# A change to a kernel

A Trainium2 kernel in raw Bass. Each change is traced through the code before it is run; then its result is given, and at the end why.

## The inputs

From the reference program:

~~~python
kernel_name = 'mk_vit_tower_d4_tok_img768_r4_b3973d'
~~~

The reference program's inputs, by name, type and shape:

~~~text
x: float32 [16, 3, 96, 96]
L0_tok_W: float32 [192, 768]
L0_tok_b: float32 [192]
L0_tok_pos: float32 [1, 36, 192]
L0_attn_W_attn: float32 [192, 576]
L0_attn_b_attn: float32 [576]
L0_attn_W_proj: float32 [192, 192]
L0_attn_b_proj: float32 [192]
L0_ffn_router_w: float32 [192, 8]
L0_ffn_router_b: float32 [8]
L0_ffn_w1: float32 [8, 192, 512]
L0_ffn_w2: float32 [8, 192, 512]
L0_ffn_w3: float32 [8, 512, 192]
L1_attn_qkv_w: float32 [576, 192]
L1_attn_proj_w: float32 [192, 192]
L1_attn_proj_b: float32 [192]
L1_ffn_qkv_w: float32 [192, 2304]
L1_ffn_qkv_b: float32 [2304]
L1_ffn_q_norm_w: float32 [64]
L1_ffn_q_norm_b: float32 [64]
L1_ffn_k_norm_w: float32 [64]
L1_ffn_k_norm_b: float32 [64]
L1_ffn_wg_w: float32 [192, 10]
L1_ffn_wg0_w: float32 [192, 2]
L1_ffn_wg1_w: float32 [192, 2]
L1_ffn_proj_w: float32 [768, 192]
L1_ffn_proj_b: float32 [192]
L2_attn_gamma: float32 [192]
L2_attn_beta: float32 [192]
L2_attn_w_qkv: float32 [192, 2304]
L2_attn_w_out: float32 [768, 192]
L2_attn_b_out: float32 [192]
L2_ffn_w_router: float32 [8, 192]
L2_ffn_expert_bias: float32 [8]
L2_ffn_Wg: float32 [8, 384, 192]
L2_ffn_Wu: float32 [8, 384, 192]
L2_ffn_Wd: float32 [8, 192, 384]
L2_ffn_sg: float32 [384, 192]
L2_ffn_su: float32 [384, 192]
L2_ffn_sd: float32 [192, 384]
L3_attn_Wq: float32 [192, 192]
L3_attn_bq: float32 [192]
L3_attn_Wk: float32 [192, 192]
L3_attn_bk: float32 [192]
L3_attn_Wv: float32 [192, 192]
L3_attn_bv: float32 [192]
L3_attn_Wo: float32 [192, 192]
L3_attn_bo: float32 [192]
L3_ffn_router_w: float32 [16, 192]
L3_ffn_w1: float32 [192, 3072]
L3_ffn_w2: float32 [3072, 192]
~~~

## The kernel

This version passes the check below. Parts that the changes do not touch are left out, as marked.

~~~python
from contextlib import ExitStack
import numpy as np
import concourse.bass as bass
from concourse import mybir
ALU = mybir.AluOpType
ACT = mybir.ActivationFunctionType
F32 = mybir.dt.float32
BF16 = mybir.dt.bfloat16
X = mybir.AxisListType.X
B, N, C = 16, 36, 192
NC_ = 2
CR = (128, C - 128)
CB = (CR[0], CR[1] + 1)
TP = 96
NG = B * N // TP
TAU = 3
HB = 8
HN = HB * N
NB = N // TAU
TOKF = 768 // 128
VW = 64
EPS = 1e-5
FEPS = float(np.finfo(np.float32).eps)
class Attn:
    def __init__(self, name, heads_of_group, dim, slot, stride, token_major, rope=False, qk_norm=False,
                 mask=None, gated=False, double_ln=False):
        self.name, self.hg, self.dim, self.slot, self.stride = name, heads_of_group, dim, slot, stride
        self.ng = 12 // heads_of_group
        self.fq = heads_of_group * dim
        self.fv = heads_of_group * slot
        self.rows = heads_of_group * stride
        self.tm, self.rope, self.qk_norm = token_major, rope, qk_norm
        self.mask, self.gated, self.double_ln = mask, gated, double_ln
        self.v0 = self.ng * 2 * self.fq
        self.width = self.v0 + self.ng * self.fv
# ... lines 36 to 42 stand in the diff
        return u % self.ng, u // self.ng
class Moe:
    def __init__(self, name, slots, chunks, up, act, experts, topk, owner, lag):
        self.name, self.slots, self.chunks, self.up, self.act = name, slots, chunks, up, act
        self.experts, self.topk, self.owner, self.lag = experts, topk, owner, lag
        self.gated = {"l0f": 7, "l2f": 11, "l3f": 17}[name]
        self.rings = 1 if name == "l0f" else 2
        self.bank = 0 if up else 2
        self.per = chunks * 2
        self.units = slots * self.per
# ... lines 53 to 73 left out
        u, before = self.at(i), self.at(i - 1) if i else 0
        return i == 0 or (self.expert(u), self.unit(u)[1]) != (self.expert(before), self.unit(before)[1])
A0 = Attn("l0a", 3, 16, 32, N, True, rope=True, mask="causal")
# ... lines 77 to 79 left out
ATTNS = [A0, A1, A2, A3]
# ... lines 81 to 84 left out
MOES = [M0, M2, M3]
A0.then, A1.then, A2.then, A3.then = M0, None, M2, M3
UNIT0 = {a.name: sum(x.units for x in ATTNS[:i]) for i, a in enumerate(ATTNS)}
TM0 = {A0.name: 0, A1.name: A0.units}
# ... lines 89 to 94 left out
RING = 2
PARTS = 9
# ... lines 97 to 100 left out
PADDED = [A0, A1, A3]
# ... lines 102 to 106 left out
CONSTS = ["ident", "posb", "bias0", "mh", "rope", "masks", "bias", "gb", "qn", "ebias", "wr0", "wr1", "wr2", "wr3", "sel"]
# ... lines 108 to 126 left out
def bass_vit_tower(nc, t, out):
    with ExitStack() as ctx:
# ... lines 129 to 132 left out
        PS = ctx.enter_context(nc.psum_tensor("PS", [128, 8, 512], F32))
        PSF = PS[:, :, :].rearrange("p b n -> p (b n)")
# ... lines 135 to 139 left out
        H = sb("H", [TP, NG, C])
        XN = sb("XN", [TP, NG, 256])
        XT = sb("XT", [128, NC_, B * N])
        ACC = sb("ACC", [128, NG, C])
# ... lines 144 to 152 left out
        cst = sb("cst", [128, 128])
        mh = sb("mh", [128, 6])
        nhalf = sb("nhalf", [128, 16])
        tri = sb("tri", [128, 16, 16])
        rope = sb("rope", [TP, 2, TAU, 96])
# ... lines 158 to 161 left out
        qn = sb("qn", [128, 4])
        qs = sb("qs", [128, 4])
# ... lines 164 to 173 left out
        RD = [sb(f"RD{r}", [128, 4 * C]) for r in range(RING)]
        ACCB = MIX[0:TP, 4 * HN:4 * HN + NG * C // 2].bitcast(BF16).rearrange("p (g f) -> p g f", g=NG)
        SG = [MIX[:, r * HN:(r + 1) * HN] for r in range(2)]
        T2 = ACC[0:TP, 0:4, :].rearrange("p g f -> p (g f)")
        sm = sb("sm", [128, 4, HB])
        ssq = sb("ssq", [TP, 3, 12])
# ... lines 180 to 191 left out
        DW = [sb("DW0", [128, 4, 2 * C], F32R)]
# ... lines 193 to 195 left out
        with ExitStack() as place:
            def sb1(name, shape, dt=F32):
                return place.enter_context(nc.sbuf_tensor(name, shape, dt))
            QB = [sb1(f"QB{r}", [128, HB, 128]) for r in range(2)]
            KS = [sb1(f"KS{r}", [128, HN]) for r in range(2)]
            VS = sb1("VS", [128, HB, 768])
            ES = [sb1(f"ES{r}", [128, HN]) for r in range(2)]
            PN = [sb1(f"PN{r}", [128, HB, VW]) for r in range(2)]
            PT = [sb1(f"PT{r}", [128, 512]) for r in range(2)]
            TX = [sb1(f"TX{r}", [TP, TAU * 256]) for r in range(2)]
# ... lines 206 to 211 left out
        def weight(m, e, j):
            if m is M2:
                flat = wqkv["l1f"][:, :, :].rearrange("p c f -> p (c f)")
            elif e < 6:
# ... lines 216 to 219 left out
        def picks(m, e):
            c = e if m.experts == 8 else 8 + e
            return selr[:, c:c + 1].to_broadcast([128, 128])
# ... lines 223 to 226 left out
        WL.append(sb("WL1", [128, NC_, WG_], F32R))
        DW.append(sb("DW1", [128, 4, 2 * C], F32R))
        AH = [sb(f"AH{r}", [128, HN], F32R) for r in range(PARTS)]
        AL = [sb(f"AL{r}", [128, HN], F32R) for r in range(PARTS)]
        S = {n: sem(n) for n in (
            "in_first", "in_const", "gu_in0", "gu_in1", "dn_in0", "dn_in1", "out_written", "h_out",
# ... lines 233 to 239 stand in the diff
            "g_ready", "sg_ready", "a_ready", "am_ready", "ah_hi", "ah_lo", "w3_done",
            "gu_hi", "gu_lo", "dn_hi", "dn_lo",
            "comb_made", "ct_ready", "ct_sb", "cb_ready", "cb_sb0", "cb_sb1", "f_sb", "ysum_ready",
            "grid_ready", "grid_sb", "grid_s", "grid_e", "grid_o", "grid_turned", "grid_osb",
            "dve_step", "pool_step",
        )}
# ... lines 246 to 252 left out
        FIRST = CONSTS.index("bias0") + 1
        consts = [(dst[tuple(slice(None) for _ in dst.shape)], t[n]) for dst, n in zip(
            [cst, posb, bias[:, 0, :], mh, rope, masks, bias[:, 1:, :], gb, qn, ebias, *wr, sel], CONSTS)]
        def xt_copy(copy, c, j, grid):
            k, cols = CR[c], slice(HN * j, HN * (j + 1))
            if grid:
                for tau in range(TAU):
                    o = XT[0:k, c, cols].rearrange("k (s b m t) -> k t b s m", s=3, b=HB, t=TAU)[:, tau]
                    i = PS[0:k, 4 + 2 * j + c, tau * TP:(tau + 1) * TP].rearrange("k (b s m) -> k b s m", b=HB, s=3)
# ... lines 262 to 268 left out
        def xv_half(c, j, rows):
            return XV[0:rows, c, :].rearrange("k (b n) -> k b n", b=B)[:, HB * j:HB * (j + 1), 0:N]
        def grid_product(j):
            qkv = GQ.rearrange("p (j k f) -> p j k f", j=2, k=3)
            prod = OT[0:TP, 0:9 * C] if j == 0 else VS[0:TP, :, :].rearrange("p i f -> p (i f)")[:, 0:9 * C]
            return (prod, qkv[:, j, :, 0:C].unsqueeze(2).to_broadcast([TP, 3, 3, C]),
                    qkv[:, j, :, C:2 * C].unsqueeze(1).to_broadcast([TP, 3, 3, C]))
        def q_views(a, u, h):
            q = QB[u % 2][0:a.fq, :, h * a.stride:h * a.stride + N]
            if a.tm:
                return (q.rearrange("f b (n t) -> f b n t", t=TAU),
                        PS[0:a.fq, 0, 0:HN].rearrange("f (t b n) -> f b n t", t=TAU, b=HB))
            return q, PS[0:a.fq, 0, 0:HN].rearrange("f (b n) -> f b n", b=HB)
        block = ctx.enter_context(nc.Block())
        def tile(ap2, j, tau, width=TP):
            return ap2[:, HN * j + tau:HN * (j + 1):TAU]
        @block.sync
        def _(sp):
# ... lines 287 to 289 left out
            def qkv(a):
                for c in range(NC_):
                    sp.dma_start(wqkv[a.name][0:CB[c], c, :], t[f"wqkv_{a.name}_{c}"]).then_inc(in_att[a.name], 16)
# ... lines 293 to 315 left out
            for c in range(NC_):
                sp.dma_start(wg[0:CB[c], c, :], t[f"wg_{c}"]).then_inc(in_att["grid"], 16)
# ... lines 318 to 327 left out
            for hh in range(2):
                for par in range(2):
                    sp.dma_start(GH[N * hh:N * (hh + 1), par], GP[VW * par:VW * par + N, hh]).then_inc(S["gates_in"], 16)
            sp.wait_ge(S["v_ready"], V0["l2a"])
            sp.wait_ge(S["tm_ready"], TM0["l1f"] + A1.units)
# ... lines 333 to 349 left out
        def _(pe):
            mm, tr = nc.tensor.matmul, nc.tensor.transpose
# ... lines 352 to 369 left out
            def router(i, e, stage, j):
                wait_xt(stage, j)
                if j == 0:
                    pe.wait_ge(S["x_split"], 2 * MOES.index(STAGES[stage][1]) + 1)
# ... lines 374 to 379 left out
            def moe(m, stage):
                u0, mi = MU0[m.name], MOES.index(m)
# ... lines 382 to 426 left out
                def down(i):
                    u = m.at(i)
                    s, j, ch = m.unit(u)
                    I = u0 + i
# ... lines 431 to 436 left out
                    W, hi, lo = DW[s % RING][:, ch], AH[I % PARTS][:, :], AL[I % PARTS][:, :]
# ... lines 438 to 443 left out
                    mm(FB(j, 1), both, lo, start=False, stop=final).then_inc(S["w3_done"], 1)
                def by_tokens(j):
                    f1, f2 = summed(m, j, 0), summed(m, j, 1)
# ... lines 447 to 475 left out
            def attention(a, stage):
                u0 = UNIT0[a.name]
                W, P2 = wqkv[a.name], wp[a.name]
                def gate_logits():
                    wait_xv(a, 1)
                    for i in range(HB):
                        for c in range(NC_):
                            last = mm(PS[:, 0, i * GRP:(i + 1) * GRP], XV[0:CB[c], c, 2 * i * VW:2 * (i + 1) * VW],
                                      wr[1][0:CB[c], c, :], start=(c == 0), stop=(c == NC_ - 1))
                    last.then_inc(S["logits"], 1)
                def token_major(u):
                    g, j = a.unit(u)
                    if u >= 1:
                        if a.qk_norm:
                            pe.wait_ge(S["tm_taken"], u)
                        else:
                            pe.wait_ge(S["tm_done"], TM0[a.name] + u)
                    if g == 0:
                        wait_xt(stage, j)
                    for tau in range(TAU):
                        for c in range(NC_):
                            last = mm(PSF[0:TP, 1024 + tau * 2 * a.fq:1024 + (tau + 1) * 2 * a.fq],
                                      tile(XT[0:CB[c], c, 0:B * N], j, tau),
                                      W[0:CB[c], c, g * 2 * a.fq:(g + 1) * 2 * a.fq],
                                      start=(c == 0), stop=(c == NC_ - 1))
                    last.then_inc(S["tm_ready"], 1)
                def qk(u):
                    g, j = a.unit(u)
                    U = u0 + u
                    if a.tm:
                        pe.wait_ge(S["tm_done"], TM0[a.name] + u + 1)
                    if a.gated and u == 0:
                        pe.wait_ge(S["r_shift"], 2)
# ... lines 509 to 523 stand in the diff
                                last = tr(PS[0:a.fq, k, tau * TP:(tau + 1) * TP],
                                          TX[u % 2][:, (2 * tau + k) * a.fq:(2 * tau + k + 1) * a.fq],
                                          cst[0:TP, 0:TP])
                        else:
                            for c in range(NC_):
                                off = (2 * g + k) * a.fq
                                last = mm(PS[0:a.fq, k, 0:HN].rearrange("f (b n) -> f b n", b=HB), W[0:CB[c], c, off:off + a.fq],
                                          xv_half(c, j, CB[c]), start=(c == 0), stop=(c == NC_ - 1))
                    last.then_inc(S["qk_ready"], 1)
                def values(j, p):
                    pair, part = 4 * j + p // a.vparts, p % a.vparts
                    wait_xv(a, j)
                    if p >= 2:
                        pe.wait_ge(S["v_sb"], V0[a.name] + j * a.vpieces + p - 1)
                    for c in range(NC_):
                        last = mm(PS[:, 4 + 2 * j + p % 2, 0:384], XV[0:CB[c], c, 2 * pair * VW:2 * (pair + 1) * VW],
                                  W[0:CB[c], c, a.v0 + 384 * part:a.v0 + 384 * (part + 1)],
                                  start=(c == 0), stop=(c == NC_ - 1))
                    last.then_inc(S["v_ready"], 1)
                def scores(u):
# ... lines 544 to 551 stand in the diff
                        pe.wait_ge(S["s_taken"], U)
                    for i in range(HB // 2 if a.paired else 0):
                        last = mm(PS[0:a.rows, 5, 2 * i * N:2 * (i + 1) * N], QB[u % 2][0:VW + a.fq, i, 0:a.rows],
                                  KS[u % 2][0:VW + a.fq, 2 * i * N:2 * (i + 1) * N], start=True, stop=True)
                    for b in range(0 if a.paired else HB):
                        last = mm(PS[0:a.rows, 5, b * N:(b + 1) * N], QB[u % 2][0:a.fq, b, 0:a.rows],
                                  KS[u % 2][0:a.fq, b * N:(b + 1) * N], start=True, stop=True)
                    last.then_inc(S["s_ready"], 1)
                def turn_probs(u):
                    U = u0 + u
# ... lines 562 to 564 left out
                    for i in range(HB // 2):
                        last = tr(PS[:, 4, i * 128:i * 128 + a.rows], PN[u % 2][0:a.rows, 2 * i:2 * i + 2, :],
                                  cst[0:a.rows, 0:a.rows])
                    last.then_inc(S["pt_ready"], 1)
                def mix(u):
                    U = u0 + u
                    pe.wait_ge(S["pt_sb"], U + 1)
                    if u == 0:
                        pe.wait_ge(S["v_sb"], V0[a.name] + 2 * a.vpieces)
# ... lines 574 to 576 left out
                    for b in range(HB):
                        i, r = b // 2, VW * (b % 2)
                        for h in range(a.hg):
                            last = mm(OB[a.slot * h:a.slot * (h + 1), b % 2, i * N:(i + 1) * N],
# ... lines 581 to 584 left out
                def output(tiles, groups):
                    for t6 in tiles:
                        for g in groups:
                            last = mm(Y(t6), tile(OT[0:a.fv, g * B * N:(g + 1) * B * N], t6 // TAU, t6 % TAU), P2[:, g, :],
# ... lines 589 to 592 left out
                pe.wait_ge(S["in_const"], 16 * (len(consts) - FIRST))
                if a.gated:
                    pe.wait_ge(S["centred"], 1)
                for i in range(a.units + lag + 4):
# ... lines 597 to 615 left out
                    if i == a.first_out:
                        pe.wait_ge(S["o_sb"], u0 + a.ng)
                        if a.qk_norm:
                            pe.wait_ge(S["tm_taken"], a.units)
                        elif a.tm:
                            pe.wait_ge(S["tm_done"], TM0[a.name] + a.units)
                        output(range(TAU), range(a.ng)).then_inc(S["y_ready"], 1)
                    late = i - lag - a.units
                    if late == 2:
                        pe.wait_ge(S["o_sb"], u0 + a.units - 2)
# ... lines 626 to 628 left out
                pe.wait_ge(S["s_taken"], u0 + a.units)
                turn(stage + 1, 0)
                pe.wait_ge(S["o_sb"], u0 + a.units)
# ... lines 632 to 675 left out
            pe.wait_ge(S["in_first"], 16 * FIRST)
# ... lines 677 to 685 left out
        def _(act):
            activation = nc.scalar.activation
            def evac_xt(k, kind, a, j):
# ... lines 689 to 695 left out
                if kind == "attn":
                    copy(xv_half(0, j, 128).rearrange("k b (m t) -> k t b m", t=TAU),
                         PS[:, 4 + 2 * j, 0:HN].rearrange("k (t b m) -> k t b m", t=TAU, b=HB)).then_inc(S["xv0_ready"], 1)
# ... lines 699 to 710 left out
            def up_high(m, s, part):
# ... lines 712 to 716 left out
                activation(WH[r][:, part, 0:m.width], RG[r][:, part, 0:m.width], ACT.Copy).then_inc(S["gu_hi"], 1)
            def down_high(m, s):
# ... lines 719 to 722 left out
                activation(DW[r][:, 0:m.chunks, 0:C], RD[r][:, 0:m.chunks * C].rearrange("p (k f) -> p k f", f=C),
                           ACT.Copy).then_inc(S["dn_hi"], 1)
            def moe(m, k):
                u0, mi = MU0[m.name], MOES.index(m)
                def gate(u):
# ... lines 728 to 733 left out
                    else:
                        if u >= 12 * m.rings:
                            act.wait_ge(S["ah_lo"], u0 + m.place(u - 12 * m.rings) + 1)
                        activation(af(m, u), PS[:, m.bank + u % 2, 0:HN], m.act).then_inc(S["a_ready"], 1)
                def high(i):
# ... lines 739 to 741 left out
                    else:
                        act.wait_ge(S["a_ready"], u0 + u + 1)
                    if I >= PARTS:
                        act.wait_ge(S["w3_done"], I - PARTS + 1)
                    activation(AH[I % PARTS][:, :], af(m, u), ACT.Copy).then_inc(S["ah_hi"], 1)
                def weights_turned():
                    act.wait_ge(S["ct_ready"], mi + 1)
                    e2 = 2 * m.experts
                    activation(CT[0:e2, :].rearrange("p (j n) -> p j n", j=2), PS[0:e2, 4:7:2, 0:HN],
                               ACT.Copy).then_inc(S["ct_sb"], 1)
                def spread(e):
                    act.wait_ge(S["cb_ready"], 16 * mi + 2 * e + 1)
                    activation(weight(m, e, 0), PS[:, 6, 0:HN], ACT.Copy).then_inc(cb_sb[0], 1)
# ... lines 755 to 778 left out
                for j in range(2):
                    act.wait_ge(S["w3_done"], u0 + m.half_end(j))
                    for part in range(2):
                        activation(summed(m, j, part), FB(j, part), ACT.Copy).then_inc(S["f_sb"], 1)
            def router_tanh(i, w):
                act.wait_ge(S["r_shift"], i + 1)
                activation(rl[0:TP, 1, 0:w], rl[0:TP, 0, 0:w], ACT.Tanh, scale=1.0 / 16).then_inc(S["r_tanh"], 1)
            def router_squares(i, w):
# ... lines 787 to 789 left out
                activation(x, x, ACT.Square, bias=nhalf[0:TP, 0:1]).then_inc(S["r_square"], 1)
                act.wait_ge(S["r_square"], n + 1)
                activation(x, x, ACT.Square, scale=4.0).then_inc(S["r_square"], 1)
# ... lines 793 to 797 left out
            def attention(a, stage):
                u0 = UNIT0[a.name]
                def keys(u):
                    U = u0 + u
                    act.wait_ge(S["qk_ready"], U + 1)
                    if U >= 2:
                        act.wait_ge(S["s_ready"], U - 1)
                    if a.tm:
                        o = KS[u % 2][0:a.fq, :].rearrange("f (p t) -> f t p", t=TAU)
                        i = PS[0:a.fq, 1, 0:HN].rearrange("f (t p) -> f t p", t=TAU)
                    else:
# ... lines 809 to 825 stand in the diff
                        activation(o, i, ACT.Copy).then_inc(S["k_sb"], 1)
                def queries(u):
                    U = u0 + u
                    if u == 0:
                        act.wait_ge(S["pads"], PADDED.index(a) + 1)
# ... lines 831 to 841 stand in the diff
                    o = 384 * (p % a.vparts)
                    activation(VS[:, 4 * j + p // a.vparts, o:o + 384], PS[:, 4 + 2 * j + p % 2, 0:384],
                               ACT.Copy).then_inc(S["v_sb"], 1)
                def exps(u):
                    U = u0 + u
# ... lines 847 to 849 left out
                def probs_turned(u):
                    U = u0 + u
# ... lines 852 to 855 left out
                    activation(view(PT[u % 2][:, :]), view(PS[:, 4, :]), ACT.Copy).then_inc(S["pt_sb"], 1)
                def outs(u):
                    U = u0 + u
# ... lines 859 to 861 left out
                    activation(OT[0:a.fv, o:o + HN].rearrange("f (i r n) -> f r i n", i=4, r=2),
                               OB[0:a.fv, :, :].rearrange("f r (i n) -> f r i n", i=4), ACT.Copy).then_inc(S["o_sb"], 1)
                def square(u):
                    n = u + 1
                    act.wait_ge(S["tm_ready"], TM0[a.name] + n)
                    if u >= 1:
                        act.wait_ge(S["tm_sum"], u)
                    activation(T2[:, :], PSF[0:TP, 1024:1024 + TAU * 256], ACT.Square).then_inc(S["tm_square"], 1)
                    act.wait_ge(S["qk_ready"], u0 + u - 1)
                    activation(TX[u % 2][:, :], PSF[0:TP, 1024:1024 + TAU * 256], ACT.Copy).then_inc(S["tm_taken"], 1)
                lag = 1 if a.tm else 0
                for i in range(a.units + lag + 4):
                    if a.qk_norm and i < a.units:
                        square(i)
                    if i == 0:
                        for p in range(a.vpieces):
# ... lines 878 to 880 left out
                            if a.gated and p == 7:
                                router_exp(1, HB * GRP, 128)
                    for p in pieces(a, i):
                        vals(1, p)
                    if 0 <= i - lag < a.units:
                        keys(i - lag)
                        if a.tm:
# ... lines 888 to 893 left out
                        outs(i - lag - 4)
                    if a.then and 4 <= i < 6:
                        up_high(a.then, 0, i - 4)
                    if a.then and i == 6:
                        down_high(a.then, 0)
# ... lines 899 to 908 stand in the diff
                e = sg1[:, 1, 0:108]
                activation(e, e, ACT.Exp, scale=0.25).then_inc(S["grid_e"], 1)
            def grid_attention(stage):
                for i in range(0, NG):
                    if i == 3:
                        evac_xt(stage, "grid", None, 1)
                    act.wait_ge(S["grid_ready"], i + 1)
                    activation(GQ[:, i * 576:(i + 1) * 576].rearrange("p (n w) -> p n w", n=2),
                               PS[0:TP, 2 * (i % 2):2 * (i % 2) + 2, 0:288], ACT.Copy).then_inc(S["grid_sb"], 1)
                    if i == NG - 2:
                        exponential(0)
                for j in range(2):
                    for g in range(TAU * j, TAU * (j + 1)):
                        act.wait_ge(S["grid_turned"], g + 1)
                        activation(GT[:, 3 * g * TP:3 * (g + 1) * TP], PS[0:64, 4 + g % 2, 0:3 * TP],
                                   ACT.Copy).then_inc(S["grid_osb"], 1)
                    if j == 0:
                        exponential(1)
            for n, (dst, src) in enumerate(consts):
                nc.scalar.dma_start(dst, src).then_inc(S["in_first" if n < FIRST else "in_const"], 16)
            y = 0
            for i, (kind, arg) in enumerate(STAGES):
                if kind == "moe":
                    moe(arg, i)
                    continue
                y += 1
                if arg is A3:
                    clear_pairs()
                evac_xt(i, kind, arg, 0)
                if kind == "attn":
                    act.wait_ge(S["in_const"], 16 * (len(consts) - FIRST))
                    attention(arg, i)
                    continue
                grid_attention(i)
        @block.vector
        def _(dve):
            V = nc.vector
            count = [0]
            def link(ins):
                count[0] += 1
                ins.then_inc(S["dve_step"], 1)
                dve.wait_ge(S["dve_step"], count[0])
            def statistics(n, src, j):
# ... lines 952 to 958 left out
                V.tensor_scalar(var[:, TAU * j:TAU * (j + 1)], mv[:, TAU * j:TAU * (j + 1), 1], EPS, None,
                                ALU.add).then_inc(S["ln_stats"], 1)
            def normalised(n, src, j):
                dve.wait_ge(S["ln_rstd"], n + 1)
                for g in range(TAU * j, TAU * (j + 1)):
                    last = V.tensor_scalar(XN[:, g, 0:C], src[:, g, 0:C], mv[:, g, 0:1], rstd[:, g:g + 1],
                                           ALU.subtract, ALU.mult)
                return last
            def evac_xt(k, kind, a, j):
                def copy(o, i):
                    if kind == "attn" and a.double_ln:
                        return V.tensor_scalar(o, i, gb[0:64, 1:2], gb[0:64, 3:4], ALU.mult, ALU.add)
# ... lines 971 to 973 left out
                if kind == "attn":
                    dve.wait_ge(S["xt1_ready"], 2 * k + j + 1)
                    V.tensor_copy(xv_half(1, j, CB[1]), XT[0:CB[1], 1, HN * j:HN * (j + 1)].rearrange("k (b n) -> k b n", b=HB)
                                  ).then_inc(S["xv1_ready"], 1)
            def layer_norm(k, j, parts=(0, 1, 2)):
# ... lines 979 to 986 left out
                        statistics(n, H, j)
                if double and 1 in parts:
                    link(normalised(n, H, j))
                n, src = (n + 1, XN) if double else (n, H)
                if 1 in parts:
# ... lines 992 to 1002 stand in the diff
                r = s % RING
                dve.wait_ge(S["gu_hi"], 2 * slot_index(m, s) + part + 1)
                V.tensor_tensor(WL[r][:, part, 0:m.width], RG[r][:, part, 0:m.width],
                                WH[r][:, part, 0:m.width].bitcast(F32), ALU.subtract).then_inc(S["gu_lo"], 1)
            def down_low(m, s):
                r = s % RING
                dve.wait_ge(S["dn_hi"], slot_index(m, s) + 1)
                raw, W = RD[r][:, 0:m.chunks * C].rearrange("p (k f) -> p k f", f=C), DW[r][:, 0:m.chunks, :]
                V.tensor_tensor(W[:, :, 256:384], raw[:, :, 0:128], W[:, :, 0:128].bitcast(F32), ALU.subtract)
                V.tensor_tensor(W[:, :, C:256], raw[:, :, 128:C], W[:, :, 128:C].bitcast(F32),
                                ALU.subtract).then_inc(S["dn_lo"], 1)
            def split_x(m, j):
                mi, cols = MOES.index(m), slice(HN * j, HN * (j + 1))
# ... lines 1016 to 1021 left out
            def softmax(rows, w, parts, logits, add=None):
                G = w[0]
                view = lambda k, o, n: rl[0:rows, k, 0:G * w[1]].rearrange("p (g e) -> p g e", g=G)[:, :, o:o + n]
                for n_, (o, n) in enumerate(parts):
                    link(V.tensor_reduce(rs[0:rows, n_, 0:G], logits[:, :, o:o + n], X, ALU.max))
                    last = V.tensor_tensor(view(0, o, n), logits[:, :, o:o + n],
                                           rs[0:rows, n_, 0:G].unsqueeze(2).to_broadcast([rows, G, n]), ALU.subtract)
                return last, view
            def normalise(rows, w, parts, view, r):
                dve.wait_ge(S["r_exp"], r + 1)
                G = w[0]
                for n_, (o, n) in enumerate(parts):
                    link(V.tensor_reduce(rs[0:rows, n_, 0:G], view(1, o, n), X, ALU.add))
                    link(V.reciprocal(rs[0:rows, n_, 0:G], rs[0:rows, n_, 0:G]))
                    link(V.tensor_tensor(view(2, o, n), view(1, o, n),
                                         rs[0:rows, n_, 0:G].unsqueeze(2).to_broadcast([rows, G, n]), ALU.mult))
            def top_mask(dst, sel, rows, G, E, k):
# ... lines 1039 to 1120 left out
            def moe(m, k):
                u0, mi = MU0[m.name], MOES.index(m)
                def product(u):
                    U = u0 + u
                    dve.wait_ge(S["sg_ready"], SG0[m.name] + u + 1)
                    if u >= 12 * m.rings:
                        dve.wait_ge(S["ah_lo"], u0 + m.place(u - 12 * m.rings) + 1)
                    V.tensor_tensor(af(m, u), SG[u % 2][:, :], PS[:, 2 + u % 2, 0:HN], ALU.mult).then_inc(S["a_ready"], 1)
                def weigh(i):
                    u = m.at(i)
                    dve.wait_ge(S["a_ready"], u0 + u + 1)
                    dve.wait_ge(S["cb_ready"], 16 * mi + m.run(i) + 1)
                    V.tensor_tensor(af(m, u), af(m, u), PS[:, m.run(i) % 2, 0:HN], ALU.mult).then_inc(S["am_ready"], 1)
# ... lines 1134 to 1180 left out
            def stream(k, j):
# ... lines 1182 to 1190 left out
                elif kind == "moe":
                    dve.wait_ge(S["ysum_ready"], 2 * MOES.index(a) + j + 1)
# ... lines 1193 to 1208 left out
                else:
# ... lines 1210 to 1213 left out
                    V.tensor_tensor(flat, PS[0:TP, 2 - 2 * j, 0:2 * C], flat, ALU.add)
                    last = V.tensor_tensor(H[:, g + 2, :], Y(g + 2), H[:, g + 2, :], ALU.add)
# ... lines 1216 to 1220 left out
            def gates(a):
                dve.wait_ge(S["logits"], 2)
                logits = PS[:, 0, 0:HB * GRP].rearrange("p (g e) -> p g e", g=HB)
                parts = [(0, 10), (10, 2), (12, 2)]
                last, view = softmax(128, (HB, GRP), parts, logits)
                last.then_inc(S["r_shift"], 1)
                normalise(128, (HB, GRP), parts, view, 1)
                p, m10 = view(2, 0, 10), view(3, 0, 10)
                top_mask(m10, p, 128, HB, 10, 2)
                link(V.tensor_tensor(m10, m10, p, ALU.mult))
                tot = rs[:, 0, 0:HB]
                link(V.tensor_reduce(tot, m10, X, ALU.add))
# ... lines 1233 to 1235 left out
                link(V.tensor_scalar(w0, w0, 4.0, None, ALU.mult))
                link(V.tensor_tensor(tot, tot, view(2, 10, 2)[:, :, 1], ALU.mult))
                link(V.tensor_tensor(m10, m10, tot.unsqueeze(2).to_broadcast([128, HB, 10]), ALU.mult))
                sh = view(2, 12, 2)
                link(V.tensor_tensor(sh, sh, w0[:, :, 0:1].to_broadcast([128, HB, 2]), ALU.mult))
                for hh in range(2):
                    V.tensor_copy(GP[:, hh, 0, :], sh[:, :, hh])
                    last = V.tensor_copy(GP[:, hh, 1:6, :].rearrange("p g b -> p b g"), m10[:, :, hh:10:2])
# ... lines 1244 to 1270 stand in the diff
                    V.tensor_scalar(ssq[:, 1, :], ssq[:, 0, :], 1.0 / 64, EPS, ALU.mult, ALU.add).then_inc(S["tm_sum"], 1)
# ... lines 1272 to 1285 stand in the diff
                    last.then_inc(S["q_sb"], 1)
                def shift(u):
                    U = u0 + u
                    dve.wait_ge(S["s_ready"], U + 1)
                    if U >= 2:
                        dve.wait_ge(S["p_sb"], U - 1)
                    s = PS[0:a.rows, 5, 0:HN].rearrange("p (b k) -> p b k", b=HB)
                    e = ES[u % 2][0:a.rows, :].rearrange("p (b k) -> p b k", b=HB)
                    mx = sm[0:a.rows, 0, :]
                    if a.mask:
                        mk = masks[:, 0 if a.mask == "causal" else 1, :]
                        link(V.tensor_tensor(e, s, mk.unsqueeze(1).to_broadcast([a.rows, HB, N]), ALU.add))
                        s = e
                    link(V.tensor_reduce(mx, s, X, ALU.max))
                    V.tensor_tensor(e, s, mx.unsqueeze(2).to_broadcast([a.rows, HB, N]),
                                    ALU.subtract).then_inc(S["s_taken"], 1)
                def norm(u):
                    U = u0 + u
                    dve.wait_ge(S["e_ready"], U + 1)
                    e = ES[u % 2][0:a.rows, :].rearrange("p (b k) -> p b k", b=HB)
                    tot, inv = sm[0:a.rows, 1, :], sm[0:a.rows, 2, :]
                    link(V.tensor_reduce(tot, e, X, ALU.add))
                    link(V.reciprocal(inv, tot))
                    if a.gated:
# ... lines 1310 to 1313 left out
                        link(V.tensor_tensor(pairs, pairs, GH[:, :, g, 4 * j:4 * (j + 1)], ALU.mult))
                    if u == 0 and a in PADDED:
                        dve.wait_ge(S["pads"], PADDED.index(a) + 1)
                    if U >= 2:
                        dve.wait_ge(S["pt_ready"], U - 1)
                    V.tensor_tensor(PN[u % 2][0:a.rows, :, 0:N], e, inv.unsqueeze(2).to_broadcast([a.rows, HB, N]),
                                    ALU.mult).then_inc(S["p_sb"], 1)
                lag = 1 if a.tm else 0
# ... lines 1322 to 1335 stand in the diff
                        norm(i - lag - 2)
                    if a.then and 5 <= i < 7:
                        up_low(a.then, 0, i - 5)
                    if a.then and i == 7:
                        down_low(a.then, 0)
                    if 0 <= i - a.first_out - 1 < 3:
                        layer_norm(stage + 1, 0, (i - a.first_out - 1,))
            def grid_attention():
                qkv = GQ.rearrange("p (j k f) -> p j k f", j=2, k=3)
                for j in range(2):
                    dve.wait_ge(S["grid_sb"], 3 * j + 3)
                    prod, q, k = grid_product(j)
                    link(V.tensor_tensor(prod.rearrange("p (q k f) -> p q k f", q=3, k=3), q, k, ALU.mult))
                    sc = sg1[:, 0, 0:108]
                    link(V.tensor_reduce(sc, prod.rearrange("p (s d) -> p s d", d=16), X, ALU.add))
# ... lines 1351 to 1354 left out
                    V.tensor_tensor(e3, s3, mx.unsqueeze(3).to_broadcast([TP, 3, 12, 3]),
                                    ALU.subtract).then_inc(S["grid_s"], 1)
                    dve.wait_ge(S["grid_e"], j + 1)
                    link(V.tensor_reduce(mx, e3, X, ALU.add))
                    link(V.reciprocal(mx, mx))
                    link(V.tensor_tensor(e3, e3, mx.unsqueeze(3).to_broadcast([TP, 3, 12, 3]), ALU.mult))
# ... lines 1361 to 1363 left out
                    for ki in range(3):
                        v = qkv[:, j, ki, 2 * C:3 * C].rearrange("p (n d) -> p n d", n=12)
                        w = p4[:, :, ki, :].unsqueeze(3).to_broadcast([TP, 3, 12, 16])
                        vv = v.unsqueeze(1).to_broadcast([TP, 3, 12, 16])
                        link(V.tensor_tensor(o if ki == 0 else tmp, w, vv, ALU.mult))
                        if ki:
                            last = V.tensor_tensor(o, o, tmp, ALU.add)
# ... lines 1371 to 1378 left out
            dve.wait_ge(S["in_first"], 16 * FIRST)
            for i, (kind, arg) in enumerate(STAGES):
                if i == 0 or STAGES[i - 1][0] != "attn":
                    layer_norm(i, 0)
                second_half_in(i)
# ... lines 1384 to 1395 stand in the diff
            for j in range(2):
                stream(len(STAGES), j)
        @block.gpsimd
        def _(pool):
            G = nc.gpsimd
            count = [0]
            def link(ins):
                count[0] += 1
                ins.then_inc(S["pool_step"], 1)
                pool.wait_ge(S["pool_step"], count[0])
            G.memset(nhalf[:, :], -0.5)
            link(G.memset(tri[:, :, :], 1.0))
            link(G.affine_select(out=tri[:, :, :], in_=tri[:, :, :], compare_op=ALU.is_gt, fill=0.0, base=0,
                                 pattern=[[1, 16], [-1, 16]], channel_multiplier=0))
            def pads(a):
# ... lines 1411 to 1416 stand in the diff
                if arg is A0 or arg is A1:
                    pads(arg)
                for j in range(2):
                    for second in range(2 if double else 1):
                        pool.wait_ge(S["ln_stats"], n + 1)
                        r = rstd[:, TAU * j:TAU * (j + 1)]
                        G.tensor_tensor(r, var[:, TAU * j:TAU * (j + 1)], nhalf[0:TP, 0:TAU], ALU.pow).then_inc(S["ln_rstd"], 1)
                        n += 1
                if arg is A3:
                    pads(arg)
                if arg is A0:
                    pool.wait_ge(S["in_const"], 16 * (len(consts) - FIRST))
                if kind != "moe":
                    pool.wait_ge(S["ln_normed"], 2 * i + 2)
                    G.tensor_tensor(H[:, :, :], H[:, :, :], bias[:, 1 + y, :].unsqueeze(1).to_broadcast([TP, NG, C]),
                                    ALU.add).then_inc(S["bias_added"], 1)
                    y += 1
                elif arg.up:
                    mi, u0 = MOES.index(arg), MU0[arg.name]
                    for n_ in range(arg.units):
                        u = arg.at(n_)
                        if not arg.weighted(u):
                            continue
                        j, e = arg.unit(u)[1], arg.expert(u)
                        pool.wait_ge(S["a_ready"], u0 + u + 1)
                        pool.wait_ge(cb_sb[j], 8 * mi + e + 1)
                        G.tensor_tensor(af(arg, u), af(arg, u), weight(arg, e, j), ALU.mult).then_inc(S["am_ready"], 1)
                if kind == "attn" and arg.qk_norm:
                    for u in range(arg.units):
                        pool.wait_ge(S["tm_sum"], u + 1)
                        G.tensor_tensor(ssq[:, 2, :], ssq[:, 1, :], nhalf[0:TP, 0:12], ALU.pow).then_inc(S["tm_rstd"], 1)
def layouts(a):
# ... lines 1449 to 1518 left out
    mh = z(128, 6)
# ... lines 1520 to 1530 left out
    t["rope"] = np.stack([np.tile(w[tok], (1, 1, 6)) for w in (cos, sin)], axis=1)
# ... lines 1532 to 1548 left out
~~~

## The check

Each version is built for the chip and then run in the instruction-level simulator with its race detector on. The run must end, and the outputs must be finite and agree with the reference within bounds. A version can fail by a data race, a semaphore race, a deadlock, NaN or inf, wrong values, a read of memory that it has not written, or a refusal by the build. The simulator fills memory that was never written with NaN and refuses most reads of bytes that still belong to an earlier tile.

## Change 1, to the kernel above

~~~diff
--- before.py
+++ after.py
@@ -36,7 +36,7 @@
         self.vparts = self.ng * self.fv // 384
         self.vpieces = 4 * self.vparts
         self.units = 2 * self.ng
-        self.paired = dim == 16 and not token_major
+        self.paired = dim == 16
         self.lag = 1 if token_major else 0
         self.first_out = max(self.ng + self.lag + 4, self.units + 1 if token_major else 0)
     def unit(self, u):
@@ -233,7 +233,7 @@
             "centred", "patch_summed", "pads",
             "ln_stats", "ln_rstd", "ln_normed", "ln_turned", "xt0_ready", "xt1_ready", "xv0_ready", "xv1_ready",
             "x_high", "x1_high", "x1_low", "x_split",
-            "tm_ready", "tm_square", "tm_taken", "tm_sum", "tm_rstd", "tm_done", "qk_ready", "q_sb", "q1_sb", "k_sb", "v_ready", "v_sb",
+            "tm_ready", "tm_square", "tm_taken", "tm_sum", "tm_rstd", "tm_done", "qk_ready", "q_sb", "k_sb", "v_ready", "v_sb",
             "s_ready", "s_taken", "e_ready", "p_sb", "pt_ready", "pt_sb", "o_ready", "o_sb", "y_ready",
             "bias_added", "y_taken", "qk_pads",
             "logits", "gates_made", "gates_in", "r_shift", "r_tanh", "r_half", "r_square", "r_exp",
@@ -509,15 +509,22 @@
                     if u >= 1:
                         pe.wait_ge(S["q_sb"], U)
                         pe.wait_ge(S["k_sb"], U)
-                        if a.paired:
-                            pe.wait_ge(S["q1_sb"], u)
                     for k in range(2):
-                        if a.paired:
+                        if a.paired and a.tm:
+                            for tau in range(TAU):
+                                for r in range(2):
+                                    o = (2 * tau + k) * VW
+                                    last = mm(PS[VW * r:VW * (r + 1), k, tau * TP // 2:(tau + 1) * TP // 2].rearrange("f (i m) -> f i m", m=NB),
+                                              TX[u % 2][:, o:o + VW],
+                                              cst[0:TP, 0:TP].rearrange("p (i r m) -> p r i m", r=2, m=NB)[:, r],
+                                              start=True, stop=True)
+                        elif a.paired:
+                            wide = VW if k == 0 else a.fq
                             for r in range(2):
                                 for c in range(NC_):
                                     off = (2 * g + k) * a.fq
-                                    last = mm(PS[VW * r:VW * r + a.fq, k, 0:HN // 2].rearrange("f (b n) -> f b n", n=N),
-                                              W[0:CB[c], c, off:off + a.fq], xv_half(c, j, CB[c])[:, r:HB:2, :],
+                                    last = mm(PS[VW * r:VW * r + wide, k, 0:HN // 2].rearrange("f (b n) -> f b n", n=N),
+                                              W[0:CB[c], c, off:off + wide], xv_half(c, j, CB[c])[:, r:HB:2, :],
                                               start=(c == 0), stop=(c == NC_ - 1))
                         elif a.tm:
                             for tau in range(TAU):
@@ -544,8 +551,6 @@
                     U = u0 + u
                     pe.wait_ge(S["q_sb"], U + 1)
                     pe.wait_ge(S["k_sb"], U + 1)
-                    if a.paired:
-                        pe.wait_ge(S["q1_sb"], u + 1)
                     if u == 0:
                         pe.wait_ge(S["v_sb"], V0[a.name] + a.vpieces)
                     if u >= 1:
@@ -809,17 +814,16 @@
                         o, i = KS[u % 2][0:a.fq, :], PS[0:a.fq, 1, 0:HN]
                     if a.paired:
                         if u == 0:
-                            act.wait_ge(S["qk_pads"], 1)
+                            act.wait_ge(S["qk_pads"], PADDED.index(a) // 2 + 1)
                         for r in range(2):
                             rows = slice(VW * r, VW * r + a.fq)
+                            if a.tm:
+                                o = KS[u % 2][rows, :].rearrange("f (i r m t) -> f r t i m", r=2, m=NB, t=TAU)[:, r]
+                                last = activation(o, PS[rows, 1, 0:HN // 2].rearrange("f (t i m) -> f t i m", t=TAU, m=NB), ACT.Copy)
+                                continue
                             last = activation(KS[u % 2][rows, :].rearrange("f (i r n) -> f i r n", r=2, n=N)[:, :, r],
                                               PS[rows, 1, 0:HN // 2].rearrange("f (i n) -> f i n", n=N), ACT.Copy)
                         last.then_inc(S["k_sb"], 1)
-                        for h in range(a.hg):
-                            last = activation(QB[u % 2][rows, 0:HB // 2, h * N:(h + 1) * N],
-                                              PS[rows, 0, 0:HN // 2].rearrange("f (i n) -> f i n", n=N), ACT.Copy,
-                                              scale=mh[rows, h:h + 1])
-                        last.then_inc(S["q1_sb"], 1)
                     elif a.qk_norm:
                         activation(o, i, ACT.Identity, bias=qn[:, 3:4], scale=qn[:, 2:3]).then_inc(S["k_sb"], 1)
                     else:
@@ -831,11 +835,14 @@
                     if U >= 2:
                         act.wait_ge(S["s_ready"], U - 1)
                     for h in range(a.hg):
-                        o, i = q_views(a, u, h)
                         if a.qk_norm:
+                            o, i = q_views(a, u, h)
                             last = activation(o, i, ACT.Identity, bias=qs[:, 2 * h + 1:2 * h + 2], scale=qs[:, 2 * h:2 * h + 1])
                         else:
-                            last = activation(o, i, ACT.Copy, scale=mh[0:a.fq, h:h + 1])
+                            rows = VW + a.fq
+                            o = QB[u % 2][0:rows, 0:HB // 2, h * N:(h + 1) * N].rearrange("f i (m t) -> f t i m", t=TAU)
+                            last = activation(o, PS[0:rows, 0, 0:HN // 2].rearrange("f (t i m) -> f t i m", t=TAU, m=NB), ACT.Copy,
+                                              scale=mh[0:rows, h:h + 1])
                     last.then_inc(S["q_sb"], 1)
                 def vals(j, p):
                     act.wait_ge(S["v_ready"], V0[a.name] + j * a.vpieces + p + 1)
@@ -899,10 +906,9 @@
                     if a is A0 and i == 7:
                         activation(selr[:, :], sel[:, 0:24], ACT.Copy)
             def clear_pairs():
-                zero = nhalf[:, 0:1].to_broadcast([128, 4 * 128])
+                zero = nhalf[:, 0:1].to_broadcast([128, HN])
                 for r in range(2):
-                    activation(QB[r][:, 0:HB // 2, :].rearrange("p i n -> p (i n)"), zero, ACT.Copy, scale=0.0)
-                    last = activation(KS[r][:, :], zero[:, 0:HN], ACT.Copy, scale=0.0)
+                    last = activation(KS[r][:, :], zero, ACT.Copy, scale=0.0)
                 last.then_inc(S["qk_pads"], 1)
             def exponential(j):
                 act.wait_ge(S["grid_s"], j + 1)
@@ -992,11 +998,36 @@
                     statistics(n, src, j)
                 if 2 in parts:
                     normalised(n, src, j).then_inc(S["ln_normed"], 1)
+            def rotate(a, u):
+                u0, f2 = UNIT0[a.name], TAU * 2 * a.fq
+                src, t2 = PSF[0:TP, 1024:1024 + f2], T2[:, 0:f2]
+                if u == 0:
+                    dve.wait_ge(S["qk_pads"], 1)
+                if u >= 2:
+                    dve.wait_ge(S["qk_ready"], u0 + u - 1)
+                dve.wait_ge(S["tm_ready"], TM0[a.name] + u + 1)
+                co = rope[:, 0, :, :].rearrange("p t f -> p (t f)")
+                si = rope[:, 1, :, :].rearrange("p t f -> p (t f)")
+                V.tensor_tensor(T2[:, f2:2 * f2], src, co, ALU.mult)
+                V.tensor_tensor(t2[:, 0:f2:2], src[:, 1:f2:2], si[:, 0:f2:2], ALU.mult)
+                link(V.tensor_tensor(t2[:, 1:f2:2], src[:, 0:f2:2], si[:, 1:f2:2], ALU.mult))
+                V.tensor_tensor(TX[u % 2][:, 0:2 * TAU * VW].rearrange("p (n x) -> p n x", x=VW)[:, :, 0:a.fq],
+                                T2[:, f2:2 * f2].rearrange("p (n x) -> p n x", x=a.fq),
+                                t2.rearrange("p (n x) -> p n x", x=a.fq), ALU.add).then_inc(S["tm_done"], 1)
+            def first_rotation(a):
+                dve.wait_ge(S["in_const"], 16 * (len(consts) - FIRST))
+                for h in range(2):
+                    V.tensor_scalar(qs[:, 2 * h:2 * h + 1], qn[:, 0:1], mh[:, 3 + h:4 + h], None, ALU.mult)
+                    last = V.tensor_scalar(qs[:, 2 * h + 1:2 * h + 2], qn[:, 1:2], mh[:, 3 + h:4 + h], None, ALU.mult)
+                link(last)
+                rotate(a, 0)
             def second_half_in(k):
                 kind, a = STAGES[k]
                 if kind != "moe":
                     evac_xt(k, kind, a, 0)
                 layer_norm(k, 1)
+                if a is A0:
+                    first_rotation(a)
                 if kind != "moe":
                     evac_xt(k, kind, a, 1)
             def up_low(m, s, part):
@@ -1244,27 +1275,12 @@
                 last.then_inc(S["gates_made"], 1)
             def attention(a, stage):
                 u0 = UNIT0[a.name]
-                def token_major(u):
-                    n = TM0[a.name] + u
-                    f2 = TAU * 2 * a.fq
-                    src = PSF[0:TP, 1024:1024 + f2]
-                    tx, t2 = TX[u % 2][:, 0:f2], T2[:, 0:f2]
-                    if a.rope:
-                        if u >= 2:
-                            dve.wait_ge(S["qk_ready"], u0 + u - 1)
-                        dve.wait_ge(S["tm_ready"], n + 1)
-                        co = rope[:, 0, :, :].rearrange("p t f -> p (t f)")
-                        si = rope[:, 1, :, :].rearrange("p t f -> p (t f)")
-                        V.tensor_tensor(tx, src, co, ALU.mult)
-                        V.tensor_tensor(t2[:, 0:f2:2], src[:, 1:f2:2], si[:, 0:f2:2], ALU.mult)
-                        link(V.tensor_tensor(t2[:, 1:f2:2], src[:, 0:f2:2], si[:, 1:f2:2], ALU.mult))
-                        V.tensor_tensor(tx, tx, t2, ALU.add).then_inc(S["tm_done"], 1)
-                    else:
-                        dve.wait_ge(S["tm_rstd"], u + 1)
-                        dve.wait_ge(S["tm_taken"], u + 1)
-                        V.tensor_tensor(tx.rearrange("p (h d) -> p h d", d=64), tx.rearrange("p (h d) -> p h d", d=64),
-                                        ssq[:, 2, :].unsqueeze(2).to_broadcast([TP, 12, 64]),
-                                        ALU.mult).then_inc(S["tm_done"], 1)
+                def normalised_heads(u):
+                    dve.wait_ge(S["tm_rstd"], u + 1)
+                    dve.wait_ge(S["tm_taken"], u + 1)
+                    tx = TX[u % 2][:, 0:TAU * 2 * a.fq].rearrange("p (h d) -> p h d", d=64)
+                    V.tensor_tensor(tx, tx, ssq[:, 2, :].unsqueeze(2).to_broadcast([TP, 12, 64]),
+                                    ALU.mult).then_inc(S["tm_done"], 1)
                 def mean_square(u):
                     dve.wait_ge(S["tm_square"], u + 1)
                     link(V.tensor_reduce(ssq[:, 0, :], T2[:, :].rearrange("p (h d) -> p h d", d=64), X, ALU.add))
@@ -1272,14 +1288,13 @@
                 def queries(u):
                     U = u0 + u
                     dve.wait_ge(S["qk_ready"], U + 1)
-                    if u == 0 and a.paired:
-                        dve.wait_ge(S["qk_pads"], 1)
                     if U >= 2:
                         dve.wait_ge(S["s_ready"], U - 1)
+                    rows = VW + a.fq
                     for h in range(a.hg if a.paired else 0):
-                        last = V.tensor_scalar(QB[u % 2][0:a.fq, 0:HB // 2, h * N:(h + 1) * N],
-                                               PS[0:a.fq, 0, 0:HN // 2].rearrange("f (i n) -> f i n", n=N),
-                                               mh[0:a.fq, h:h + 1], None, ALU.mult)
+                        last = V.tensor_scalar(QB[u % 2][0:rows, 0:HB // 2, h * N:(h + 1) * N],
+                                               PS[0:rows, 0, 0:HN // 2].rearrange("f (i n) -> f i n", n=N),
+                                               mh[0:rows, h:h + 1], None, ALU.mult)
                     for h in range(0 if a.paired else a.hg):
                         o, i = q_views(a, u, h)
                         last = V.tensor_scalar(o, i, mh[0:a.fq, 3 + h:4 + h], None, ALU.mult)
@@ -1322,14 +1337,14 @@
                 for i in range(a.units + lag + 4):
                     if a.qk_norm and i < a.units:
                         mean_square(i)
-                    if a.rope and i < a.units:
-                        token_major(i)
+                    if a.rope and 1 <= i < a.units:
+                        rotate(a, i)
                     if not a.tm and 0 <= i - lag < a.units:
                         queries(i - lag)
                     if 0 <= i - lag - 1 < a.units:
                         shift(i - lag - 1)
                     if a.qk_norm and i < a.units:
-                        token_major(i)
+                        normalised_heads(i)
                     if a.gated and i == 0:
                         gates(a)
                     if 0 <= i - lag - 2 < a.units:
@@ -1384,12 +1399,6 @@
                 if kind == "moe":
                     moe(arg, i)
                 elif kind == "attn":
-                    if arg is A0:
-                        dve.wait_ge(S["in_const"], 16 * (len(consts) - FIRST))
-                        for h in range(2):
-                            V.tensor_scalar(qs[:, 2 * h:2 * h + 1], qn[:, 0:1], mh[:, 3 + h:4 + h], None, ALU.mult)
-                            last = V.tensor_scalar(qs[:, 2 * h + 1:2 * h + 2], qn[:, 1:2], mh[:, 3 + h:4 + h], None, ALU.mult)
-                        link(last)
                     attention(arg, i)
                 else:
                     grid_attention()
@@ -1411,6 +1420,11 @@
                 for r in range(2):
                     last = G.memset(PN[r][:, :, N:], 0.0)
                 last.then_inc(S["pads"], 1)
+                if a is A0:
+                    for r in range(2):
+                        G.memset(TX[r][:, 0:2 * TAU * VW], 0.0)
+                        last = G.memset(KS[r][:, :], 0.0)
+                    last.then_inc(S["qk_pads"], 1)
             y = n = 0
             for i, (kind, arg) in enumerate(STAGES):
                 double, moe = kind == "attn" and arg.double_ln, kind == "moe"
~~~

### Trace

1. Hunks in order.
- `paired = dim == 16`: A0 (3 heads, dim 16, token major) becomes paired. Here fq=48, rows=108, ng=4, units=8.
- `q1_sb` leaves the semaphore list and loses both PE waits.
- PE `qk`: A0 gets identity products into banks 0 and 1. A3's k==0 product widens to 64 columns.
- ACT `keys`: `qk_pads` threshold changes, A0 gets a KS form, and the QB writes go.
- ACT `queries`: A0 reads 112 rows of bank 0.
- `clear_pairs`: only KS is cleared.
- DVE: `rotate` and `first_rotation` are added, with the first trip inside `second_half_in`. `queries` covers 112 rows. The constants block moves.
- Pool `pads`: TX and KS memsets, then `qk_pads`.

2. Is any other unit now paired? The old kernel raised `qk_pads` only in `clear_pairs`, at A3. A paired A2 would have waited before that point and hung. The kernel passed, so A2 is not paired. A1 has 64-wide heads (`d=64`). The paired set is A0 and A3.

3. `rotate` shapes. f2 = 3*96 = 288. `T2[:, f2:2 * f2]` is columns 288..575 of 768, disjoint from t2. The source is PSF 1024..1311, all in bank 2. The TX destination is 2*3*64 = 384 columns seen as 6 x 64, of which 48 each are written, against two 6 x 48 inputs. Block n is 2*tau+k in the source, since token_major writes each tau as 96 columns, q then k. PE reads offset `(2 * tau + k) * VW`, so the layouts agree. The add takes two SBUF inputs, both from partition 0, and each multiply takes one PSUM input.

4. `rotate` order. The third multiply is linked. Does the wait also cover the first two? They precede it on the strict-FIFO VectorE queue, as the old three instructions did, and `dve_step` reaches the total only once every link has fired. The link also puts a completed wait between the writers and the add. T2 of trip u is overwritten in trip u+1, after that add on the same in-order queue; the link sits before the add, but trip u+1 first waits for `tm_ready`, which PE raises only after its wait for `tm_done` from that add, so the WAR rests on that chain. A write streaming behind an earlier read at equal pace likely does not overtake it, but the order here comes from those waits.

5. TX reuse. TX[u%2] was read by qk(u-2). Trip 2 waits `qk_ready` >= 1, which is qk(0) done. Trip 7 waits >= 6, which is qk(5) done. Trips 0 and 1 need the memset. Trip 0 waits `qk_pads` >= 1, raised by the last KS memset, after both TX memsets. The GPSIMD page says a core starts instruction N+1 only after its share of N, and completion needs all eight cores, so the last increment covers the earlier memsets. Columns 48..63 of each block stay zero, since `[:, :, 0:a.fq]` never touches them. PE sees them ordered through `tm_done`.

6. PE `qk` for A0. lhsT is TX[96, 64]. rhs is the identity's columns split (i r m), 4 x 2 x 12, with r fixed: 48 columns. The output is `PS[64r:64r+64, k, 48tau:48tau+48]`. Row p of TX is (b, m), because `tile` steps by 3 over 288 columns, and b = 2i+r. So partition half r receives batch 2i+r in order (tau, i, m). Last write: tau=2, columns 96..143 in both halves. Each product is a lone `start=True, stop=True`, so another product clearing has_written bits loses nothing. Output partitions start at 0 and 64, which are legal column tiles, and both operands start at partition 0. Banks 0 and 1 are free once `q_sb` >= U and `k_sb` >= U.

7. ACT `keys` for A0. The output (i r m t) at fixed r gives column (2i+r)*36+3m+t. The input (t i m) matches step 6. Both are 3 x 4 x 12. Rows are 0..47 and 64..111. The `continue` skips the plain form and `last` carries `k_sb`. Do the off-diagonal blocks stay zero? Only diagonal ones are written after the memset, in all eight units, so yes. KS reuse is held by `s_ready` >= U-1, and the memset by `qk_pads` >= 1.

8. ACT `queries` for A0. It reads PS[0:112, 0, 0:144]. Rows 48..63 come from the zero padding and 64..111 from r=1, so all are written. QB rows 0..111, blocks 0..3, columns 0..107 are filled by three heads. `scores` reads exactly QB[0:112, i, 0:108] and KS[0:112, 72i:72i+72]. Block-diagonal KS gives batch 2i from rows 0..47 and 2i+1 from rows 64..111. Column h*N equals A0's stride of N. mh rows 64..111 of columns 0..2 served A3's second half before. A0's old scale used the same columns in rows 0..47, so the scaling is the same.

9. A3's wide product. For g=3, off = 288 and off+64 = 352, inside the q/k width of 384. Rows 48..63 hold sixteen k features, finite. They reach QB multiplied by `mh[48:64, h]`. The code filling mh is partly left out, though it starts as `z(128, 6)`. Even if nonzero, KS rows 48..63 are zero from `clear_pairs`, which still writes `KS[r][:, :]`, and `keys` writes only 48 rows per half. The contribution is zero.

10. Lost QB clear. Does any reader see an unwritten or older tile's byte in A3? QB is freed space that AH, AL and the like may share with the MoE stage. The scores read only rows 0..111 and columns 0..107 of four blocks, all rewritten by DVE `queries`. Its writes follow `qk_ready` from A3's qk, issued on PE after the MoE products, and `s_ready` >= U-1 covers the same slot in A2. The dropped `qk_pads` wait guarded only the QB clear, so nothing it protected remains.

11. `q1_sb` removal. ACT no longer reads bank 0 in A3. DVE reads all 112 rows and raises `q_sb`; ACT reads bank 1 and raises `k_sb`. Both are still waited for by `qk` and `scores`. No printed line uses the old name.

12. `qk_pads` has two incrementers, Pool in A0 and ACT at A3. Can ACT's meet the >= 1 waits? ACT's own A0 `keys` needs >= 1 before it can reach `clear_pairs`, and A3 lies behind DVE's A0 work. The A3 threshold is 2//2+1 = 2, needing both. No ambiguity.

13. Early rotation as a deadlock. DVE now waits `tm_ready` >= 1 before evacuating half 1. PE needs `in_const`, issued by ACT at the start, and `wait_xt(stage, 0)` for g=0, j=0. Half 0 is evacuated by DVE before `layer_norm(k, 1)`. `turn` for half 1 needs `ln_normed`, already raised in that layer_norm. A cycle would need PE to consume half 1 before `token_major(0)`. Lines 597 to 615 are left out, so that order is not visible; unit 0 itself needs half 0 only.

14. Early bytes. `first_rotation` waits `in_const` before reading mh, qn and rope. qs is complete by `link(last)`, long before A1. T2 lies in ACC; no printed line uses ACC that early. The Pool memsets of TX and KS run at stage 0, before any MoE tile shares the space. The patch input lines are left out.

15. Weighing. No printed line shows a fault. The riskiest new access is the 112-row bank 0 read for A0, closed by the TX memset with `dve.wait_ge(S["qk_pads"], 1)` and the 64-wide lhsT. The remaining exposure is a hang from the early rotation through PE's unseen order. The forecast is a pass.

Verdict before the run: it passes the check (chance of passing: 83 in 100).

### Result

The version passed the check. It also gave the right result on a Trainium2 chip.

## Why change 1 passed

A near version failed with a data race:

~~~text
PsumBankConflict: PSUM bank conflict (core 0): Activation READ(PS) and the earlier DVE READ(PS) both use PSUM bank 0, partitions 0-31, and nothing orders them: the earlier instruction is DVE instruction #972 and engine Activation is only synchronized with DVE instructions through #968.
[cut]
~~~

From that version to this one:

~~~diff
--- before.py
+++ after.py
@@ -234,5 +234,5 @@
             "ln_stats", "ln_rstd", "ln_normed", "ln_turned", "xt0_ready", "xt1_ready", "xv0_ready", "xv1_ready",
             "x_high", "x1_high", "x1_low", "x_split",
-            "tm_ready", "tm_square", "tm_taken", "tm_sum", "tm_rstd", "tm_done", "qk_ready", "q_sb", "q1_sb", "k_sb", "v_ready", "v_sb",
+            "tm_ready", "tm_square", "tm_taken", "tm_sum", "tm_rstd", "tm_done", "qk_ready", "q_sb", "k_sb", "v_ready", "v_sb",
             "s_ready", "s_taken", "e_ready", "p_sb", "pt_ready", "pt_sb", "o_ready", "o_sb", "y_ready",
             "bias_added", "y_taken", "qk_pads",
@@ -510,6 +510,4 @@
                         pe.wait_ge(S["q_sb"], U)
                         pe.wait_ge(S["k_sb"], U)
-                        if a.paired and not a.tm:
-                            pe.wait_ge(S["q1_sb"], u)
                     for k in range(2):
                         if a.paired and a.tm:
@@ -554,6 +552,4 @@
                     pe.wait_ge(S["q_sb"], U + 1)
                     pe.wait_ge(S["k_sb"], U + 1)
-                    if a.paired and not a.tm:
-                        pe.wait_ge(S["q1_sb"], u + 1)
                     if u == 0:
                         pe.wait_ge(S["v_sb"], V0[a.name] + a.vpieces)
@@ -829,9 +825,4 @@
                                               PS[rows, 1, 0:HN // 2].rearrange("f (i n) -> f i n", n=N), ACT.Copy)
                         last.then_inc(S["k_sb"], 1)
-                        if not a.tm:
-                            rows, h = VW + a.fq, a.hg - 1
-                            activation(QB[u % 2][0:rows, 0:HB // 2, h * N:(h + 1) * N],
-                                       PS[0:rows, 0, 0:HN // 2].rearrange("f (i n) -> f i n", n=N), ACT.Copy,
-                                       scale=mh[0:rows, h:h + 1]).then_inc(S["q1_sb"], 1)
                     elif a.qk_norm:
                         activation(o, i, ACT.Identity, bias=qn[:, 3:4], scale=qn[:, 2:3]).then_inc(S["k_sb"], 1)
@@ -1301,5 +1292,5 @@
                         dve.wait_ge(S["s_ready"], U - 1)
                     rows = VW + a.fq
-                    for h in range(a.hg - 1 if a.paired else 0):
+                    for h in range(a.hg if a.paired else 0):
                         last = V.tensor_scalar(QB[u % 2][0:rows, 0:HB // 2, h * N:(h + 1) * N],
                                                PS[0:rows, 0, 0:HN // 2].rearrange("f (i n) -> f i n", n=N),
~~~

It could most easily break in A3's bank 0. The queries product now writes rows 0..127 there, its readers take rows 0..111, and what orders them after the product is `qk_ready`.

This version keeps one reading engine. DVE runs `for h in range(a.hg if a.paired else 0)` over `PS[0:rows, 0, 0:HN // 2]`, while ACT `keys` reads only `PS[rows, 1, ...]`, bank 1. The single `q_sb` then covers every QB write, and PE waits for it before scoring and before refilling bank 0.

The near version left the last head to ACT, reading `PS[0:rows, 0, 0:HN // 2]` with `rows` = 112. DVE read the same rows for the other heads. Both followed the same matmul and neither waited for the other. The message names exactly this: Activation READ and DVE READ, bank 0, partitions 0-31.

The kernel before the change also had both engines in bank 0, but DVE took rows 0..47 and ACT rows 64..111, so they lay in different quadrants.

The deciding rule is that two engines may not touch one bank and quadrant unordered, reads included. The message shows it, and the PSUM page states it with measurements on trn2. The near version on a chip: not run.

The trace in hindsight. The forecast was right. Step 11 decided it: "ACT no longer reads bank 0 in A3" removes the second reader, and DVE's `q_sb` covers all heads. It did not spell out that rows 0..111 now touch all four quadrants, so a split of heads between engines would collide. 

Step 13 rested on the left-out PE order; the simulator and chip passes settle that the early rotation does not hang. Step 4's claim that a write "does not overtake" an earlier read is a guess from queue order. Steps 9 and 14 leaned on left-out mh and patch lines; the right values settle those for these inputs.

To carry over. When a change widens a PSUM read to more partitions, list for that bank and each 32-partition quadrant every engine that reads it after the same semaphore; a split between ScalarE and VectorE that was safe by disjoint quadrants stops being safe once both touch one quadrant and nothing orders them.
